# Two pre-norm graph layers: adjacency product, then five gated recurrent steps

A Trainium2 kernel in Tile, and a series of changes to it. Each change is traced through the code, then its result is given.

Sixteen batches are handled as eight pairs, and every adjacency product of a pair is done either directly (`aggregate_plainly`, pairs 0 and 1 of the first layer) or by 26 block products gathered in four PSUM banks (`b1` to `b4`; the first layer takes `pg` tiles in place of `b1` and `b2`). A generator, `prelude`, normalizes a pair, applies the first layer, parks the residual in DRAM (`x1s`) and normalizes again; its pieces are woven into the recurrent steps through `place(k)`. `step` alternates between two pairs in flight: TensorE aggregates and computes gate sums, ScalarE applies sigmoid and tanh, VectorE updates `hT`, and 32×32 transposes with DRAM round trips turn `hT` into the natural layout. Almost every instruction is pinned in program order on its engine by `pin`, and all transfers go through `nc.sync`. Tiles rotate through a fixed number of slots per tag, so a first write waits until every accessor of an earlier tile in that slot is done.

## The reference

~~~python
import numpy as np
import jax
import jax.numpy as jnp
def _softmax(x, axis=-1):
    return jax.nn.softmax(x, axis=axis)
def _gelu(x):
    return jax.nn.gelu(x, approximate=True)
def _silu(x):
    return jax.nn.silu(x)
def _sigmoid(x):
    return jax.nn.sigmoid(x)
def _layernorm(x, axis=-1, eps=1e-5):
    m = jnp.mean(x, axis=axis, keepdims=True)
    v = jnp.var(x, axis=axis, keepdims=True)
    return (x - m) / jnp.sqrt(v + eps)
def _scatter_add(tgt, idx, src, axis=0):
    return tgt.at[idx].add(src)
def _segment_sum(src, seg, n):
    return jax.ops.segment_sum(src, seg, n)
kernel_name = 'mk_adj_preln_d2_adj_128_8f1b4a'
def setup_inputs(seed: int = 0):
    np.random.seed(seed)
    _w = jnp.asarray
    def _rec_inputs():
        import jax
        import jax.numpy as jnp
        _gk = jax.random.key(seed)
        x = 7.22e-05 + 1 * jax.random.normal(jax.random.fold_in(_gk, 1), (16, 1024, 128), jnp.float32)
        _a = jax.random.bernoulli(jax.random.fold_in(_gk, 2), 0.015625, (1024, 1024))
        _a = jnp.logical_or(_a, jnp.eye(1024, dtype=bool))
        _af = _a.astype(jnp.float32)
        _af = _af * jax.random.uniform(jax.random.fold_in(_gk, 3), (1024, 1024), jnp.float32, 0.05, 1)
        adj = _af
        return x, adj
    x, adj = _rec_inputs()
    def _L0_gnn_setup():
        import jax, jax.numpy as jnp
        import numpy as np
        B, N, C_IN, C_OUT = (8, 8192, 128, 128)
        key = jax.random.key(seed)
        k1, k2, k3, k4 = jax.random.split(key, 4)
        stdv = 1.0 / np.sqrt(C_OUT)
        X = jax.random.normal(k1, (B, N, C_IN), dtype=jnp.float32)
        adj = jax.random.uniform(k2, (N, N), dtype=jnp.float32)
        weight = jax.random.uniform(k3, (C_IN, C_OUT), minval=-stdv, maxval=stdv, dtype=jnp.float32)
        bias = jax.random.uniform(k4, (C_OUT,), minval=-stdv, maxval=stdv, dtype=jnp.float32)
        return {'X': X, 'adj': adj, 'weight': weight, 'bias': bias}
    _L0_gnn_all = _L0_gnn_setup()
    _L0_gnn_in = {k: v for k, v in _L0_gnn_all.items() if k in ('weight', 'bias', )}
    del _L0_gnn_all
    def _L1_gnn_setup():
        import jax, jax.numpy as jnp
        import numpy as np
        B, N, D = (32, 1024, 128)
        TIME_STEP = 5
        key = jax.random.key(seed)
        ks = jax.random.split(key, 12)
        s2 = 1.0 / np.sqrt(2 * D)
        s1 = 1.0 / np.sqrt(D)
        return {'input': jax.random.normal(ks[0], (B, N, D), jnp.float32), 'in_matrix': jax.random.uniform(ks[1], (N, N), jnp.float32), 'out_matrix': jax.random.uniform(ks[2], (N, N), jnp.float32), 'w3_w': jax.random.normal(ks[3], (D, 2 * D), jnp.float32) * s2, 'w3_b': jnp.zeros((D,), jnp.float32), 'u3_w': jax.random.normal(ks[4], (D, D), jnp.float32) * s1, 'u3_b': jnp.zeros((D,), jnp.float32), 'w4_w': jax.random.normal(ks[5], (D, 2 * D), jnp.float32) * s2, 'w4_b': jnp.zeros((D,), jnp.float32), 'w5_w': jax.random.normal(ks[6], (D, 2 * D), jnp.float32) * s2, 'w5_b': jnp.zeros((D,), jnp.float32), 'u5_w': jax.random.normal(ks[7], (D, D), jnp.float32) * s1, 'u5_b': jnp.zeros((D,), jnp.float32), 'time_step': TIME_STEP}
    _L1_gnn_all = _L1_gnn_setup()
    _L1_gnn_in = {k: v for k, v in _L1_gnn_all.items() if k in ('w3_w', 'w3_b', 'u3_w', 'u3_b', 'w4_w', 'w4_b', 'w5_w', 'w5_b', 'u5_w', 'u5_b', )}
    del _L1_gnn_all
    return {
        "x": x,
        "adj": adj,
        "L0_gnn_weight": _L0_gnn_in["weight"],
        "L0_gnn_bias": _L0_gnn_in["bias"],
        "L1_gnn_w3_w": _L1_gnn_in["w3_w"],
        "L1_gnn_w3_b": _L1_gnn_in["w3_b"],
        "L1_gnn_u3_w": _L1_gnn_in["u3_w"],
        "L1_gnn_u3_b": _L1_gnn_in["u3_b"],
        "L1_gnn_w4_w": _L1_gnn_in["w4_w"],
        "L1_gnn_w4_b": _L1_gnn_in["w4_b"],
        "L1_gnn_w5_w": _L1_gnn_in["w5_w"],
        "L1_gnn_w5_b": _L1_gnn_in["w5_b"],
        "L1_gnn_u5_w": _L1_gnn_in["u5_w"],
        "L1_gnn_u5_b": _L1_gnn_in["u5_b"],
    }
def reference(x, adj, L0_gnn_weight, L0_gnn_bias, L1_gnn_w3_w, L1_gnn_w3_b, L1_gnn_u3_w, L1_gnn_u3_b, L1_gnn_w4_w, L1_gnn_w4_b, L1_gnn_w5_w, L1_gnn_w5_b, L1_gnn_u5_w, L1_gnn_u5_b):
    import jax
    import jax.numpy as jnp
    def _L0_gnn_ref(X, adj, weight, bias):
        import jax, jax.numpy as jnp
        import numpy as np
        B, N, C_IN, C_OUT = (8, 8192, 128, 128)
        support = jnp.einsum('bnc,co->bno', X, weight)
        out = jnp.einsum('nm,bmo->bno', adj, support)
        return out + bias
    def _L1_gnn_ref(input, in_matrix, out_matrix, w3_w, w3_b, u3_w, u3_b, w4_w, w4_b, w5_w, w5_b, u5_w, u5_b, time_step):
        import jax, jax.numpy as jnp
        import numpy as np
        B, N, D = (32, 1024, 128)
        TIME_STEP = 5
        def step(h, _):
            m_in = jnp.einsum('nm,bmd->bnd', in_matrix, h)
            m_out = jnp.einsum('nm,bmd->bnd', out_matrix, h)
            av = jnp.concatenate([m_in, m_out], axis=-1)
            u3 = h @ u3_w.T + u3_b
            z = jax.nn.sigmoid(av @ w3_w.T + w3_b + u3)
            r = jax.nn.sigmoid(av @ w4_w.T + w4_b + u3)
            hv = jnp.tanh(av @ w5_w.T + w5_b + (r * h @ u5_w.T + u5_b))
            h = (1.0 - z) * h + z * hv
            return (h, None)
        h, _ = jax.lax.scan(step, input, None, length=time_step)
        return h
    h = jnp.maximum(_layernorm(x, axis=-1), 0.0)
    x = x + _L0_gnn_ref(h, adj, L0_gnn_weight, L0_gnn_bias)
    h = jnp.maximum(_layernorm(x, axis=-1), 0.0)
    x = x + _L1_gnn_ref(h, adj, adj, L1_gnn_w3_w, L1_gnn_w3_b, L1_gnn_u3_w, L1_gnn_u3_b, L1_gnn_w4_w, L1_gnn_w4_b, L1_gnn_w5_w, L1_gnn_w5_b, L1_gnn_u5_w, L1_gnn_u5_b, 5)
    return x
_drawn_inputs = setup_inputs
def setup_inputs(seed=0):
    import zlib
    import numpy as np
    out = dict(_drawn_inputs(seed))
    spreads = {'L1_gnn_w3_b': (0.0, 0.1),
     'L1_gnn_u3_b': (0.0, 0.1),
     'L1_gnn_w4_b': (0.0, 0.8),
     'L1_gnn_w5_b': (0.0, 0.1),
     'L1_gnn_u5_b': (0.0, 0.1)}
    factors = {}
    for name, (base, spread) in spreads.items():
        noise = np.random.default_rng([zlib.crc32(name.encode()), seed]).standard_normal(out[name].shape)
        drawn = base * np.exp(spread * noise) if base else spread * noise
        out[name] = jnp.asarray(drawn.astype(out[name].dtype))
    for name, factor in factors.items():
        out[name] = (out[name] * factor).astype(out[name].dtype)
    return out
~~~

## The kernel

This version passes the check below.

~~~python
from contextlib import ExitStack
import concourse.bass as bass
import concourse.tile as tile
from concourse import mybir
from concourse._compat import with_exitstack
from concourse.masks import make_identity
F32 = mybir.dt.float32
AF = mybir.ActivationFunctionType
ALU = mybir.AluOpType
PSUM = bass.MemoryType.PSUM
P = 128
HALF = 512
BLK = 256
STEPS = 5
EPS = 1e-5
SQ = 32
NSQ = P // SQ
W3A, W3B, W4A, W4B, W5A, W5B, U3, U5, WG = range(9)
B3, B4, B5, BU3, BU5 = range(5)
EARLY = (
    ("=p3", "p3"),
    ("=p2", "p2"),
    ("a3", "q3", "+", "q4"),
    ("a9", "p3", "+", "a3"),
    ("a10", "p2", "-", "a3"),
    ("a1", "q1", "-", "q3"),
    ("a7", "p3", "-", "a1"),
    ("a2", "q1", "+", "q2"),
    ("a8", "p2", "+", "a2"),
    ("a4", "q1", "+", "q4"),
    ("=q4", "q4"),
    ("a13", "p4", "+", "a9"),
)
LATE = (
    ("a6 a5", "p23", "+", "q23"),
    ("a15", "p1", "+", "a8"),
    ("a18", "p4", "+", "a15"),
    ("a16", "a18", "-", "a2"),
    ("a17", "a16", "+", "a1"),
    ("=p1", "p1"),
    ("=p4", "p4"),
    ("a19", "q4", "+", "a18"),
    ("a14", "p1", "-", "a7"),
    ("a11", "q2", "+", "a3"),
    ("a12", "a13", "+", "a10"),
)
FORM = {a: i for i, a in enumerate(" ".join(f[0] for f in EARLY + LATE).split())}
PRODUCTS = (
    ("T", "=p3", 1, 0),
    ("U", "=p2", 1, 1),
    ("V", "a9", 2, 0),
    ("W", "a10", 2, 1),
    ("X", "a3", 3, 0),
    ("R", "a7", 1, 0),
    ("S", "a8", 1, 1),
    ("D1", "a4", 4, 0),
    ("D2", "=q4", 4, 0),
    ("O", "a13", 3, 0),
    ("Y", "a1", 1, 0),
    ("Z", "a2", 1, 1),
    ("M", "a5", 2, 0),
    ("N", "a6", 2, 1),
    ("J", "a16", 4, 0),
    ("K", "a17", 1, 0),
    ("L", "a18", 1, 1),
    ("A1", "=p1", 3, 0),
    ("A2", "=p4", 3, 0),
    ("F", "a19", 4, 0),
    ("H", "a14", 1, 0),
    ("I", "a15", 1, 1),
    ("E", "a11", 2, 0),
    ("G", "=q4", 2, 1),
    ("B", "a12", 1, 0),
    ("C", "=p4", 1, 1),
)
RIGHT = {p[0]: i for i, p in enumerate(PRODUCTS)}
OPENS = {"T": 1, "V": 2, "X": 3, "D1": 4, "J": 4, "F": 4}
RIGHT_SUMS = (
    ("N", "R24", "-", "R14"),
    ("Z", "R21", "-", "R24"),
    ("T", "R31", "-", "R34"),
    ("B", "R32", "+", "R33"),
    ("G", "R44", "-", "R34"),
    ("S", "N", "-", "R21"),
    ("t0", "R13", "+", "R14"),
    ("J", "R12", "+", "t0"),
    ("t1", "R23", "+", "R24"),
    ("K", "J", "-", "t1"),
    ("H", "t1", "-", "t0"),
    ("t2", "R31", "+", "R33"),
    ("R", "H", "-", "t2"),
    ("Y", "R", "-", "R12"),
    ("t3", "R12", "+", "R32"),
    ("M", "t3", "-", "R42"),
    ("t4", "K", "+", "B"),
    ("W", "t4", "-", "R22"),
    ("O", "R42", "-", "t4"),
    ("U", "W", "+", "R21"),
    ("X", "W", "m", "R34"),
    ("V", "O", "-", "R34"),
    ("A2", "R41", "-", "O"),
    ("F", "O", "+", "R43"),
    ("L", "t1", "-", "F"),
    ("I", "R14", "-", "L"),
    ("t5", "t1", "-", "R44"),
    ("C", "R43", "-", "t5"),
    ("t6", "R11", "+", "S"),
    ("D1", "t6", "-", "R"),
    ("D2", "A2", "-", "D1"),
)
SINGLES = (("A1", 0, 0), ("E", 1, 1))
ANY, BLOCK, HOLD = range(3)
FREE = (7, 10, 17, 24)
PLAIN = ((0, 0), (1, 1), (0, 1), (1, 0))
UNITS = ((1, 0), (1, 1), (0, 0), (0, 1))
@with_exitstack
def tile_two_gnn_layers(
    ctx: ExitStack,
    tc: tile.TileContext,
    x: bass.AP,
    adjT: bass.AP,
    weights: bass.AP,
    biases: bass.AP,
    gbias: bass.AP,
    out: bass.AP,
):
    nc = tc.nc
    pin = tc.keep_in_program_order
    B, N, D = x.shape
    NC = N // P
    NH = N // HALF
    CH = HALF // P
    NB = N // BLK
    SB = BLK // P
    pairs = B // 2
    const = ctx.enter_context(tc.tile_pool(name="const", bufs=1))
    pre = ctx.enter_context(tc.tile_pool(name="pre", bufs=4))
    nat = ctx.enter_context(tc.tile_pool(name="nat", bufs=4))
    flip = ctx.enter_context(tc.tile_pool(name="flip", bufs=2))
    tr = ctx.enter_context(tc.tile_pool(name="tr", bufs=6))
    agg = ctx.enter_context(tc.tile_pool(name="agg", bufs=1))
    work = ctx.enter_context(tc.tile_pool(name="work", bufs=4))
    small = ctx.enter_context(tc.tile_pool(name="small", bufs=2))
    dram = ctx.enter_context(tc.tile_pool(name="dram", bufs=1, space=bass.MemoryType.DRAM))
    ps_m = ctx.enter_context(tc.tile_pool(name="ps_m", bufs=1, space=PSUM))
    ps_g = ctx.enter_context(tc.tile_pool(name="ps_g", bufs=4, space=PSUM))
    def dma(out, in_):
        pin(nc.sync.dma_start(out=out, in_=in_))
    def by_slots(ap):
        return ap.rearrange("(p c) d -> p c d", c=NC)
    def load_x(b, parts=1):
        xt = pre.tile([P, NC, D], F32, tag="xt", name=f"xt_{b}")
        for k in range(parts):
            cs = bass.ts(k, NC // parts)
            dma(xt[:, cs], by_slots(x[b])[:, cs])
        return xt
    right_op = const.tile([P, len(PRODUCTS), SB, BLK], F32, tag="right", name="right_op")
    forms = const.tile([P, len(FORM), SB, D], F32, tag="forms", name="forms")
    raw = [[None] * NH for _ in range(NB)]
    def load_adj(i, g):
        if g == 0:
            t = nat.tile([P, N], F32, tag="hN", name=f"raw_{i}")
        else:
            first = len(FORM) - (NB - i) * 2 * SB
            t = forms[:, first : first + 2 * SB].rearrange("p s j d -> p (s j d)")
        raw[i][g] = t.rearrange("p (c n) -> p c n", c=SB)
        dma(raw[i][g], adjT[:, bass.ts(i, SB), bass.ts(g, HALF)])
    xts = {0: load_x(0, 2)}
    load_adj(0, 0)
    xts[1] = load_x(1)
    for g in range(NH):
        for i in range(NB):
            if (i, g) != (0, 0):
                load_adj(i, g)
    for b in range(2, 4):
        xts[b] = load_x(b)
    for name, i, j in SINGLES:
        dma(right_op[:, RIGHT[name]], adjT[:, bass.ts(i, SB), bass.ts(j, BLK)])
    gb = const.tile([P, D], F32, tag="gb", name="gb")
    dma(gb, gbias.to_broadcast([P, D]))
    w_sb = const.tile([P, 9, D], F32, tag="w", name="w_sb")
    dma(w_sb, weights)
    b_sb = const.tile([P, 5], F32, tag="b", name="b_sb")
    dma(b_sb, biases)
    mhalf = const.tile([P, NC], F32, tag="mhalf", name="mhalf")
    pin(nc.gpsimd.memset(mhalf, -0.5))
    ident = const.tile([P, P], F32, tag="ident", name="ident")
    make_identity(nc, ident)
    between = {}
    def adj_sums(first, last):
        def operand(name):
            if name in RIGHT:
                return right_op[:, RIGHT[name]]
            if name in between:
                return between[name]
            i, j = int(name[1]) - 1, int(name[2]) - 1
            return raw[i][j // 2][:, :, bass.ts(j % 2, BLK)]
        for dst, a, op, b in RIGHT_SUMS[first:last]:
            if dst not in RIGHT:
                tag = "rz"[len(between) % 2]
                t = work.tile([P, HALF], F32, tag=tag, name=f"between_{dst}")
                between[dst] = t.rearrange("p (c n) -> p c n", c=SB)
            o = operand(dst)
            if op == "+":
                pin(nc.vector.tensor_add(o, operand(a), operand(b)))
            elif op == "-":
                pin(nc.vector.tensor_sub(o, operand(a), operand(b)))
            else:
                pin(
                    nc.vector.scalar_tensor_tensor(
                        o, operand(a), -1.0, operand(b), ALU.mult, ALU.subtract
                    )
                )
    bsum = const.tile([P, 3], F32, tag="bsum", name="bsum")
    def weight_sums():
        for wa, wb in ((W3A, W3B), (W4A, W4B), (W5A, W5B)):
            pin(nc.vector.tensor_add(w_sb[:, wa, :], w_sb[:, wa, :], w_sb[:, wb, :]))
        pin(nc.vector.tensor_sub(w_sb[:, W3A, :], w_sb[:, W3A, :], w_sb[:, W4A, :]))
        for i, (ba, bb) in enumerate(((B3, BU3), (B4, BU3), (B5, BU5))):
            pin(nc.vector.tensor_add(bsum[:, i : i + 1], b_sb[:, ba : ba + 1], b_sb[:, bb : bb + 1]))
    def normalize(dst, src, nm, then, in_halves=False):
        stats, mv, ve, rstd, nmr = {}, {}, {}, {}, {}
        every, first, second = range(NC), range(CH), range(CH, NC)
        def statistics(i, cs):
            if i not in stats:
                stats[i] = small.tile([P, NC, 6], F32, tag="stats", name=f"stats_{nm}{i}")
            for c in cs:
                pin(nc.vector.bn_stats(stats[i][:, c, :], src[i][:, c, :]))
        def scales(i, cs=every):
            if i not in mv:
                mv[i] = small.tile([P, NC, 2], F32, tag="mv", name=f"mv_{nm}{i}")
                ve[i] = small.tile([P, NC], F32, tag="ve", name=f"ve_{nm}{i}")
                rstd[i] = small.tile([P, NC], F32, tag="rstd", name=f"rstd_{nm}{i}")
                nmr[i] = small.tile([P, NC], F32, tag="nmr", name=f"nmr_{nm}{i}")
            for c in cs:
                pin(nc.vector.bn_aggr(mv[i][:, c, :], stats[i][:, c, :]))
            part = slice(cs[0], cs[-1] + 1)
            pin(nc.vector.tensor_scalar_add(ve[i][:, part], mv[i][:, part, 1], EPS))
            pin(nc.gpsimd.tensor_tensor(rstd[i][:, part], ve[i][:, part], mhalf[:, part], ALU.pow))
        def shift(i, cs=every):
            part = slice(cs[0], cs[-1] + 1)
            pin(
                nc.vector.scalar_tensor_tensor(
                    nmr[i][:, part], mv[i][:, part, 0], -1.0, rstd[i][:, part], ALU.mult, ALU.mult
                )
            )
        def relu(i, cs=every):
            for c in cs:
                pin(
                    nc.scalar.activation(
                        dst[i][:, :, c, :],
                        src[i][:, c, :].rearrange("p (a e) -> p a e", e=SQ),
                        AF.Relu,
                        bias=nmr[i][:, c : c + 1],
                        scale=rstd[i][:, c : c + 1],
                    )
                )
        yield ANY
        if in_halves:
            for cs in (first, second):
                statistics(0, cs)
                scales(0, cs)
            shift(0, first)
            relu(0, first)
            statistics(1, first)
            shift(0, second)
            relu(0, second)
            statistics(1, second)
            scales(1)
            shift(1)
            relu(1)
            then(0)
            then(1)
            return
        statistics(0, first)
        yield ANY
        statistics(0, second)
        yield ANY
        scales(0)
        yield ANY
        statistics(1, first)
        yield ANY
        shift(0)
        relu(0, first)
        statistics(1, second)
        yield ANY
        relu(0, second)
        then(0)
        scales(1)
        yield ANY
        shift(1)
        relu(1, first)
        yield ANY
        relu(1, second)
        then(1)
    def make_forms(hN, which):
        def operand(name):
            names = name.split()
            if names[0] in FORM:
                f = forms[:, FORM[names[0]] : FORM[names[0]] + len(names)]
                return f.rearrange("p i s (a e) -> p a (i s) e", e=SQ)
            h, first, last = hN["pq".index(name[0])], int(name[1]), int(name[-1])
            return h[:, :, (first - 1) * SB : last * SB, :]
        def piece(form):
            def run():
                o = operand(form[0])
                if len(form) == 2:
                    pin(nc.scalar.copy(o, operand(form[1])))
                elif form[2] == "+":
                    pin(nc.vector.tensor_add(o, operand(form[1]), operand(form[3])))
                else:
                    pin(nc.vector.tensor_sub(o, operand(form[1]), operand(form[3])))
            return run
        return [piece(f) for f in which]
    def aggregate(hN, nm, place, spare=False):
        banks = {}
        late = make_forms(hN, LATE)
        def halves(bank):
            return banks[bank].rearrange("p (h n) -> p h n", h=2)
        def multiply(k):
            name, form, bank, half = PRODUCTS[k]
            opens = OPENS.get(name)
            if opens:
                if spare and opens < 3:
                    banks[bank] = ps_g.tile([P, HALF], F32, tag="pg", name=f"b{name}_{nm}")
                else:
                    banks[bank] = ps_m.tile([P, HALF], F32, tag=f"b{bank}", name=f"b{name}_{nm}")
            for c in range(SB):
                pin(
                    nc.tensor.matmul(
                        halves(bank)[:, half],
                        forms[:, FORM[form], c, :],
                        right_op[:, RIGHT[name], c, :],
                        start=bool(opens) and c == 0,
                        stop=c == SB - 1,
                        skip_group_check=True,
                    )
                )
        def pair_of(bank, name):
            t = agg.tile([P, 2, BLK], F32, tag="tap", name=f"{name}_{nm}", bufs=4)
            pin(nc.scalar.copy(t, halves(bank)))
            return t
        def one_of(bank, name):
            t = agg.tile([P, BLK], F32, tag=name, name=f"{name}_{nm}")
            pin(nc.scalar.copy(t, halves(bank)[:, 0]))
            return t
        def scratch(name):
            return agg.tile([P, BLK], F32, tag=name, name=f"{name}_{nm}")
        def add(o, a, b):
            pin(nc.vector.tensor_add(o, a, b))
        def sub(o, a, b):
            pin(nc.vector.tensor_sub(o, a, b))
        def both(t):
            return t.unsqueeze(1).to_broadcast([P, 2, BLK])
        mT, m, v = [], {}, {}
        def blocks(i):
            return mT[i].rearrange("p (j n) -> p j n", j=NB)
        def outputs():
            for i in range(2):
                mT.append(agg.tile([P, N], F32, tag="mT", name=f"mT_{nm}_{i}", bufs=2))
                for j in range(NB):
                    m["PQ"[i] + str(j + 1)] = blocks(i)[:, j]
                m["PQ"[i]] = mT[i].rearrange("p (g h n) -> p g h n", g=2, h=2)[:, :, 1, :]
        def follow(n):
            if n == 2:
                v["tu"] = pair_of(1, "tu")
            elif n == 4:
                v["vw"] = pair_of(2, "vw")
            elif n == 5:
                v["x"] = one_of(3, "x")
            elif n == 6:
                outputs()
                v["c"] = scratch("c")
                add(v["c"], v["vw"][:, 0], v["vw"][:, 1])
            elif n == 7:
                v["rs"] = pair_of(1, "rs")
                add(m["P1"], v["tu"][:, 0], v["tu"][:, 1])
                sub(m["P1"], m["P1"], v["c"])
            elif n == 10:
                v["g"] = one_of(3, "g")
            elif n == 11:
                sub(m["Q1"], halves(4)[:, 0], v["rs"][:, 0])
                sub(m["Q1"], m["Q1"], v["rs"][:, 1])
            elif n == 12:
                v["yz"] = pair_of(1, "yz")
                v["o"] = scratch("o")
                sub(v["o"], v["g"], v["c"])
            elif n == 14:
                v["mn"] = pair_of(2, "mn")
                add(m["Q"], v["yz"], both(v["x"]))
            elif n == 15:
                v["j"] = one_of(4, "j")
            elif n == 16:
                v["f"] = scratch("f")
                add(v["f"], v["mn"][:, 0], v["mn"][:, 1])
                sub(v["f"], v["f"], v["x"])
            elif n == 17:
                v["kl"] = pair_of(1, "kl")
                add(m["Q1"], m["Q1"], v["f"])
                sub(m["P3"], v["j"], v["o"])
            elif n == 19:
                add(m["Q3"], v["kl"][:, 0], v["kl"][:, 1])
                sub(m["Q3"], m["Q3"], v["j"])
            elif n == 20:
                sub(m["Q3"], m["Q3"], v["f"])
                add(m["P1"], halves(3)[:, 0], m["P1"])
            elif n == 22:
                v["hi"] = pair_of(1, "hi")
                add(m["Q3"], halves(4)[:, 0], m["Q3"])
            elif n == 24:
                sub(m["P3"], m["P3"], v["hi"][:, 0])
                sub(m["P3"], m["P3"], v["hi"][:, 1])
            elif n == 25:
                sub(m["Q"], halves(2), m["Q"])
            elif n == 26:
                add(m["P"], halves(1), both(v["o"]))
        for k in range(len(PRODUCTS)):
            multiply(k)
            follow(k + 1)
            if k < len(late):
                late[k]()
            place(k + 1)
        return mT
    def aggregate_plainly(hN, nm, place):
        mT = [agg.tile([P, N], F32, tag="mT", name=f"mT_{nm}_{i}", bufs=2) for i in range(2)]
        k = 0
        for g in range(NH):
            for i in range(2):
                bank = ps_g.tile([P, HALF], F32, tag="pg", name=f"pq_{nm}_{i}_{g}")
                for c in range(NC):
                    pin(
                        nc.tensor.matmul(
                            bank,
                            hN[i][:, c, :],
                            raw[c // SB][g][:, c % SB],
                            start=c == 0,
                            stop=c == NC - 1,
                        )
                    )
                    if c == CH - 1:
                        k += 1
                        place(k)
                pin(nc.scalar.copy(mT[i][:, bass.ts(g, HALF)], bank))
                k += 1
                place(k)
        return mT
    def scratch_for(kind, nm):
        scratch = dram.tile([P, N], F32, tag=f"{kind}_{nm}", name=f"{kind}_{nm}")
        return scratch, scratch.rearrange("(a y) (k f) -> k y a f", a=NSQ, k=NSQ)
    def by_blocks(hN, k):
        return hN[bass.ts(k, SQ)].rearrange("y a j e -> y a (j e)")
    def natural_tile(nm, tag="hN"):
        return nat.tile([P, NSQ, NC, SQ], F32, tag=tag, name=f"{tag}_{nm}")
    def squares_of_half(sq, g):
        return sq[:, :, bass.ts(g, CH), :].rearrange("p k j e -> p j k e")
    def transposed_half(hT, g):
        return hT[:, bass.ts(g, HALF)].rearrange("p (j k e) -> p j k e", j=CH, k=NSQ)
    def natural_from(hT, nm):
        stored = {}
        for i in (1, 0):
            sq = flip.tile([P, NSQ, NC, SQ], F32, tag="sq", name=f"sq_{nm}_{i}")
            for g in range(NH):
                pin(nc.vector.transpose(squares_of_half(sq, g), transposed_half(hT[i], g)))
            scratch, stored[i] = scratch_for("fn", f"{nm}_{i}")
            dma(scratch, sq.rearrange("p k j e -> p (k j e)"))
        hN = {}
        for i in (1, 0):
            hN[i] = natural_tile(f"{nm}_{i}")
            for k in range(NSQ):
                dma(by_blocks(hN[i], k), stored[i][k])
        return [hN[0], hN[1]]
    def transposed_from(scratch, nm):
        sq = flip.tile([P, NSQ, NC, SQ], F32, tag="sq", name=f"sqt_{nm}")
        dma(sq.rearrange("p k j e -> p (k j e)"), scratch)
        hT = tr.tile([P, N], F32, tag="hT", name=f"hT_{nm}")
        def squares(g):
            return lambda: pin(nc.vector.transpose(transposed_half(hT, g), squares_of_half(sq, g)))
        return hT, [squares(g) for g in range(NH)]
    parked = {}
    x1s = {}
    begun = set()
    fixed = {}
    todo = []
    background = {"gen": None, "kind": None}
    def proceed():
        background["kind"] = next(background["gen"], None)
    def put(k, *pieces):
        fixed.setdefault(k, []).extend(pieces)
    def place(k):
        for piece in fixed.pop(k, ()):
            piece()
        if k in FREE or k in ("r1", "r3", "z2"):
            if todo and k in (10, 17, 24, "z2"):
                todo.pop(0)()
            elif background["kind"] == ANY:
                proceed()
    def prelude(pair, kept=None):
        both = (2 * pair, 2 * pair + 1)
        for b in both:
            if b not in xts:
                xts[b] = load_x(b)
        xt = [xts.pop(b) for b in both]
        yield ANY
        yield ANY
        while pair % 2 == 0 and pair > 2 and pair - 2 not in begun:
            yield HOLD
        h0 = [natural_tile(f"a{b}", "hP") for b in both]
        if kept is not None:
            slots = [h.rearrange("p a j e -> p (a j e)").rearrange("p (j d) -> p j d", d=D) for h in h0]
            h0 = [s.rearrange("p j (a e) -> p a j e", e=SQ) for s in slots]
        def add_bias(i):
            for c in range(NC):
                pin(nc.gpsimd.tensor_add(xt[i][:, c, :], xt[i][:, c, :], gb))
        yield from normalize(h0, xt, f"a{pair}", add_bias, in_halves=pair == 0)
        background["h"] = h0
        yield BLOCK
        if kept is not None:
            aT = aggregate_plainly(slots, f"a{pair}", place)
        else:
            aT = aggregate(h0, f"a{pair}", background["place"], spare=True)
        for i, g in PLAIN:
            yield ANY
            pt = ps_g.tile([P, CH, D], F32, tag="pg", name=f"po_{both[i]}_{g}")
            for j in range(CH):
                pin(
                    nc.tensor.matmul(
                        pt[:, j, :],
                        aT[i][:, bass.ts(g * CH + j, P)],
                        w_sb[:, WG, :],
                        start=True,
                        stop=True,
                    )
                )
            half = xt[i][:, bass.ts(g, CH), :]
            pin(nc.vector.tensor_add(half, pt, half))
        for i, b in enumerate(both):
            x1s[b] = dram.tile([P, NC, D], F32, tag=f"x1d_{b}", name=f"x1d_{b}")
        hN = [natural_tile(f"b{b}", "hP") for b in both]
        parked[pair] = []
        def park(i):
            scratch, blocks = scratch_for("ft", f"{both[i]}")
            for k in range(NSQ):
                dma(blocks[k], by_blocks(hN[i], k))
            dma(x1s[both[i]], xt[i])
            parked[pair].append((scratch, blocks))
        yield from normalize(hN, xt, f"b{pair}", park)
        if kept is not None:
            kept[pair] = hN
    def preludes(first):
        for pair in range(first, pairs):
            yield from prelude(pair)
    def gates(mT, hT, nm):
        def view(t, u):
            return t[u[0]][:, bass.ts(u[1], HALF)]
        def add(bank, w, moving, start, stop):
            pin(
                nc.tensor.matmul(
                    bank, w_sb[:, w, :], moving, start=start, stop=stop, skip_group_check=True
                )
            )
        banks, rh, z = {}, {}, {}
        for k, u in enumerate(UNITS):
            tag = f"{nm}_{u[0]}{u[1]}"
            pg = ps_g.tile([P, HALF], F32, tag="pg", name=f"pr_{tag}")
            add(pg, W4A, view(mT, u), True, False)
            add(pg, U3, view(hT, u), False, True)
            r = work.tile([P, HALF], F32, tag="r", name=f"r_{tag}")
            pin(nc.scalar.activation(r, pg, AF.Sigmoid, bias=bsum[:, 1:2]))
            pin(nc.vector.tensor_mul(r, r, view(hT, u)))
            banks[u], rh[u] = pg, r
            place(f"r{k}")
        for k, u in enumerate(UNITS):
            add(banks[u], W3A, view(mT, u), False, True)
            t = work.tile([P, HALF], F32, tag="z", name=f"z_{nm}_{u[0]}{u[1]}")
            pin(nc.scalar.activation(t, banks[u], AF.Sigmoid, bias=bsum[:, 0:1]))
            z[u] = t
            place(f"z{k}")
        for u in UNITS:
            tag = f"{nm}_{u[0]}{u[1]}"
            pg = ps_g.tile([P, HALF], F32, tag="pg", name=f"pv_{tag}")
            add(pg, W5A, view(mT, u), True, False)
            add(pg, U5, rh[u], False, True)
            hv = work.tile([P, HALF], F32, tag="hv", name=f"hv_{tag}", bufs=3)
            pin(nc.scalar.activation(hv, pg, AF.Tanh, bias=bsum[:, 2:3]))
            h = view(hT, u)
            pin(nc.vector.tensor_sub(hv, hv, h))
            pin(nc.vector.tensor_mul(hv, hv, z[u]))
            pin(nc.vector.tensor_add(h, h, hv))
    state = {}
    def begin(i, pair, hN):
        state[i] = {"pair": pair, "step": 0, "hN": hN}
    def transposes(i, pair):
        both = {k: transposed_from(parked[pair][k][0], f"{2 * pair + k}") for k in (1, 0)}
        state[i]["next hT"] = [both[k][0] for k in range(2)]
        return both[1][1] + both[0][1]
    GATE_PLACES = ("r0", "r0", "r0", "r1", "r2", "r3", "z0", "z0", "z1", "z2", "z2", "z3")
    def step(i):
        st = state[i]
        pair, n = st["pair"], st["step"]
        nm = f"{pair}_{n}"
        if n == 0:
            st["hT"] = st.pop("next hT")
        hT = st["hT"]
        last = n == STEPS - 1
        final = last and pair == pairs - 1
        follower = pair + 2
        new = None
        if last and follower < pairs:
            for k, piece in zip(("r0", "r1", "r2", "r3"), transposes(i, follower)):
                put(k, piece)
            new = [natural_tile(f"{follower}_{k}", "hP") for k in range(2)]
            for k in (1, 0):
                for q in range(NSQ):
                    dma(by_blocks(new[k], q), parked[follower][k][1][q])
        if final:
            st["x1"] = [load_x1(2 * pair + k) for k in range(2)]
        mT = aggregate(st["hN"], nm, place)
        begun.add(pair)
        if background["kind"] == HOLD:
            proceed()
        other = state[1 - i]
        block = background["kind"] == BLOCK
        following = background["h"] if block else other["hN"] if other["pair"] is not None else None
        if following is not None:
            for k, piece in zip(GATE_PLACES, make_forms(following, EARLY)):
                put(k, piece)
        gates(mT, hT, nm)
        if final:
            finish(pair, hT)
            st["pair"] = None
            return
        for piece in fixed.pop("layout", ()):
            piece()
        hN = natural_from(hT, nm)
        st["step"] += 1
        st["hN"] = hN
        if last:
            for k in range(2):
                todo.extend(output(2 * pair + k, hN[k]))
            if new is not None:
                nxt = st["next hT"]
                begin(i, follower, new)
                state[i]["next hT"] = nxt
            else:
                st["pair"] = None
        if block:
            ops = dict(zip(range(14, 26), make_forms(other["hN"], EARLY)))
            background["place"] = lambda k: ops[k]() if k in ops else None
            proceed()
            for k in range(1, 5):
                put(k, proceed)
    def load_x1(b):
        x1 = pre.tile([P, NC, D], F32, tag="xt", name=f"x1_{b}")
        dma(x1, x1s[b])
        return x1
    def finish(pair, hT):
        x1 = state[pair % 2]["x1"]
        banks = {}
        for k, (i, g) in enumerate(UNITS):
            banks[i, g] = ps_m.tile([P, CH, D], F32, tag=f"b{k + 1}", name=f"pf_{i}_{g}")
            half = x1[i][:, bass.ts(g, CH), :]
            pin(
                nc.tensor.matmul(
                    banks[i, g], ident, half, start=True, stop=False, skip_group_check=True
                )
            )
        for i, g in UNITS:
            for j in range(CH):
                pin(
                    nc.tensor.matmul(
                        banks[i, g][:, j, :],
                        hT[i][:, bass.ts(g * CH + j, P)],
                        ident,
                        start=False,
                        stop=True,
                        skip_group_check=True,
                    )
                )
            half = x1[i][:, bass.ts(g, CH), :]
            pin(nc.scalar.copy(half, banks[i, g]))
            dma(by_slots(out[2 * pair + i])[:, bass.ts(g, CH)], half)
    def output(b, h):
        x1 = load_x1(b)
        def piece(g):
            def run():
                js = bass.ts(g, CH)
                part = x1[:, js, :].rearrange("p j (a e) -> p a j e", e=SQ)
                pin(nc.vector.tensor_add(part, part, h[:, :, js, :]))
                if g == NH - 1:
                    dma(by_slots(out[b]), x1)
            return run
        return [piece(g) for g in range(NH)]
    kept = {}
    one, two = prelude(0, kept), prelude(1, kept)
    def run(gen, n=1):
        for _ in range(n):
            next(gen, None)
    def later(gen, n=1):
        return lambda: run(gen, n)
    run(one, 4)
    put(1, lambda: adj_sums(0, 5))
    put(2, lambda: adj_sums(5, 10))
    put(3, lambda: adj_sums(10, 15))
    put(4, later(two, 5))
    put(5, later(two, 2))
    put(6, later(two, 2))
    put(7, later(two, 2), lambda: adj_sums(15, 19))
    put(8, lambda: adj_sums(19, 23))
    run(one)
    def begin_first():
        begin(0, 0, kept[0])
        early = make_forms(kept[0], EARLY)
        for piece in early[:4]:
            piece()
        put(7, *early[4:8])
        put(8, *early[8:])
        squares = transposes(0, 0)
        put(4, squares[0], squares[1])
        put(5, squares[2], squares[3])
    put(1, later(one, 4))
    put(2, later(one, 2))
    put(3, later(one, 2))
    put(4, later(one, 2), lambda: adj_sums(23, 27))
    put(5, later(one, 2), lambda: adj_sums(27, len(RIGHT_SUMS)))
    put(6, begin_first)
    run(two)
    weight_sums()
    def begin_second():
        begin(1, 1, kept[1])
        put("layout", *transposes(1, 1))
        background["gen"] = preludes(2)
        proceed()
    for k in range(1, 5):
        put(k, later(two))
    for k in range(6, 22, 2):
        put(k, later(two))
    put(22, begin_second)
    state[1] = {"pair": None}
    step(0)
    step(1)
    while any(st["pair"] is not None for st in state.values()):
        for i in range(2):
            if state[i]["pair"] is not None:
                step(i)
    for piece in todo:
        piece()
def kernel(**inputs):
    import numpy as np
    import concourse.bacc as bacc
    from concourse.bass_utils import run_bass_kernel_spmd
    def at(name):
        return np.asarray(inputs[name])
    B, N, D = at("x").shape
    nch = N // P
    adj = at("adj").reshape(P, nch, P, nch)
    mats = []
    for name in ("L1_gnn_w3_w", "L1_gnn_w4_w", "L1_gnn_w5_w"):
        w = at(name)
        mats += [w[:, :D].T, w[:, D:].T]
    mats += [at("L1_gnn_u3_w").T, at("L1_gnn_u5_w").T, at("L0_gnn_weight")]
    cols = [at(f"L1_gnn_{n}_b") for n in ("w3", "w4", "w5", "u3", "u5")]
    laid = {
        "x": at("x"),
        "adjT": adj.transpose(2, 3, 1, 0).reshape(P, nch, N),
        "weights": np.stack(mats, axis=1),
        "biases": np.stack(cols, axis=1),
        "gbias": at("L0_gnn_bias").reshape(1, D),
    }
    nc = bacc.Bacc("TRN2", target_bir_lowering=False, num_devices=1)
    arrays, args = {}, []
    for name, a in laid.items():
        a = np.ascontiguousarray(a)
        arrays[f"in_{name}_dram"] = a
        args.append(nc.dram_tensor(f"in_{name}_dram", a.shape, mybir.dt.from_np(a.dtype), kind="ExternalInput").ap())
    args.append(nc.dram_tensor("out_0_dram", (B, N, D), F32, kind="ExternalOutput").ap())
    with tile.TileContext(nc) as tc:
        tile_two_gnn_layers(tc, *args)
    r = run_bass_kernel_spmd(nc, [arrays], core_ids=[0])
    return r.results[0]["out_0_dram"]
~~~

## The check

Each version is built for the chip and then run in the instruction-level simulator with its race detector on. The run must end, and the outputs must be finite and agree with the reference within bounds. A version can fail by a data race (a PSUM bank conflict among them), a semaphore race, a deadlock, NaN or inf, wrong values, a read of memory that it has not written, or a refusal by the build. The simulator fills memory that was never written with NaN and refuses most reads of bytes that still belong to an earlier tile. Tile gives a tile its slot at its first write; tiles of one tag take their slots in the order in which the code first writes them, while other ready work may be reordered; a deadlock over slots is found when the kernel is built.

## Change 1, to the kernel above

~~~diff
--- before.py
+++ after.py
@@ -269,8 +269,6 @@
             scales(1)
             shift(1)
             relu(1)
-            then(0)
-            then(1)
             return
         statistics(0, first)
         yield ANY
@@ -285,8 +283,8 @@
         statistics(1, second)
         yield ANY
         relu(0, second)
+        scales(1)
         then(0)
-        scales(1)
         yield ANY
         shift(1)
         relu(1, first)
@@ -340,8 +338,8 @@
             t = agg.tile([P, 2, BLK], F32, tag="tap", name=f"{name}_{nm}", bufs=4)
             pin(nc.scalar.copy(t, halves(bank)))
             return t
-        def one_of(bank, name):
-            t = agg.tile([P, BLK], F32, tag=name, name=f"{name}_{nm}")
+        def one_of(bank, name, tag=None):
+            t = agg.tile([P, BLK], F32, tag=tag or name, name=f"{name}_{nm}")
             pin(nc.scalar.copy(t, halves(bank)[:, 0]))
             return t
         def scratch(name):
@@ -378,8 +376,10 @@
                 sub(m["P1"], m["P1"], v["c"])
             elif n == 10:
                 v["g"] = one_of(3, "g")
+            elif n == 9:
+                v["d"] = one_of(4, "d", "j")
             elif n == 11:
-                sub(m["Q1"], halves(4)[:, 0], v["rs"][:, 0])
+                sub(m["Q1"], v["d"], v["rs"][:, 0])
                 sub(m["Q1"], m["Q1"], v["rs"][:, 1])
             elif n == 12:
                 v["yz"] = pair_of(1, "yz")
@@ -477,6 +477,7 @@
             return lambda: pin(nc.vector.transpose(transposed_half(hT, g), squares_of_half(sq, g)))
         return hT, [squares(g) for g in range(NH)]
     parked = {}
+    bias_of = {}
     x1s = {}
     begun = set()
     fixed = {}
@@ -511,7 +512,10 @@
         def add_bias(i):
             for c in range(NC):
                 pin(nc.gpsimd.tensor_add(xt[i][:, c, :], xt[i][:, c, :], gb))
-        yield from normalize(h0, xt, f"a{pair}", add_bias, in_halves=pair == 0)
+        if kept is not None:
+            bias_of[pair] = lambda: [add_bias(i) for i in range(2)]
+        then = add_bias if kept is None else lambda i: None
+        yield from normalize(h0, xt, f"a{pair}", then, in_halves=pair == 0)
         background["h"] = h0
         yield BLOCK
         if kept is not None:
@@ -629,6 +633,8 @@
             finish(pair, hT)
             st["pair"] = None
             return
+        if last and not final:
+            st["x1"] = [load_x1(2 * pair + k) for k in range(2)]
         for piece in fixed.pop("layout", ()):
             piece()
         hN = natural_from(hT, nm)
@@ -636,7 +642,7 @@
         st["hN"] = hN
         if last:
             for k in range(2):
-                todo.extend(output(2 * pair + k, hN[k]))
+                todo.extend(output(2 * pair + k, st["x1"][k], hN[k]))
             if new is not None:
                 nxt = st["next hT"]
                 begin(i, follower, new)
@@ -679,8 +685,7 @@
             half = x1[i][:, bass.ts(g, CH), :]
             pin(nc.scalar.copy(half, banks[i, g]))
             dma(by_slots(out[2 * pair + i])[:, bass.ts(g, CH)], half)
-    def output(b, h):
-        x1 = load_x1(b)
+    def output(b, x1, h):
         def piece(g):
             def run():
                 js = bass.ts(g, CH)
@@ -703,9 +708,9 @@
     put(3, lambda: adj_sums(10, 15))
     put(4, later(two, 5))
     put(5, later(two, 2))
-    put(6, later(two, 2))
+    put(6, later(two, 2), lambda: bias_of[0]())
     put(7, later(two, 2), lambda: adj_sums(15, 19))
-    put(8, lambda: adj_sums(19, 23))
+    put(8, lambda: adj_sums(19, 23), lambda: bias_of[1]())
     run(one)
     def begin_first():
         begin(0, 0, kept[0])
~~~

The change defers pair 0's and 1's `add_bias` to places 6 and 8, copies bank 4 into a `d` tile on tag `j`, moves `scales(1)` before `then(0)`, and loads `x1` before `natural_from`. Two things are to be checked: whether `gb` enters each `xt` once, after its `relu` and before the `pt` addition, and whether the `xt` slots for `load_x1` are freed by earlier-issued work.

`run(one, 4)` issues both `relu` passes of pair 0. `bias_of[0]()` runs at place 6 of that pair's plain aggregation, while its first `tensor_add(half, pt, half)` comes with `later(one, 4)` at place 1 of pair 1's. For pair 1, `later(two, 2)` at place 7 issues `relu(1, second)` and stops at `BLOCK`; place 8 calls `bias_of[1]()`, and its `pt` additions follow its own aggregation. These two pairs have an empty `then`, and later pairs keep `add_bias`, so each `xt` receives `gb` once.

Tag `xt` has four slots. In pair 1's last step two hold batches 8 and 9 of `prelude(4)`, which stays at `HOLD` until pair 2 begins. The others hold pair 0's `x1`, whose four pieces run at places 10, 17, 24 and `z2`, with the stores at 17 and `z2`. `load_x1` is issued after `gates`, so both stores stand ahead of it on `nc.sync`.

The new `d` is read at `n == 11`, before `j` takes the same slot at `n == 15`.

Verdict: it passes the check.

Result: the version passed the check.

## Change 2, on top of change 1

~~~diff
--- before.py
+++ after.py
@@ -164,7 +164,10 @@
             first = len(FORM) - (NB - i) * 2 * SB
             t = forms[:, first : first + 2 * SB].rearrange("p s j d -> p (s j d)")
         raw[i][g] = t.rearrange("p (c n) -> p c n", c=SB)
-        dma(raw[i][g], adjT[:, bass.ts(i, SB), bass.ts(g, HALF)])
+        parts = SB if (i, g) == (0, 0) else 1
+        for k in range(parts):
+            cs = bass.ts(k, SB // parts)
+            dma(raw[i][g][:, cs], adjT[:, bass.ts(i, SB), bass.ts(g, HALF)][:, cs])
     xts = {0: load_x(0, 2)}
     load_adj(0, 0)
     xts[1] = load_x(1)
@@ -212,12 +215,14 @@
                     )
                 )
     bsum = const.tile([P, 3], F32, tag="bsum", name="bsum")
+    nb3 = const.tile([P, 1], F32, tag="nb3", name="nb3")
     def weight_sums():
         for wa, wb in ((W3A, W3B), (W4A, W4B), (W5A, W5B)):
             pin(nc.vector.tensor_add(w_sb[:, wa, :], w_sb[:, wa, :], w_sb[:, wb, :]))
         pin(nc.vector.tensor_sub(w_sb[:, W3A, :], w_sb[:, W3A, :], w_sb[:, W4A, :]))
         for i, (ba, bb) in enumerate(((B3, BU3), (B4, BU3), (B5, BU5))):
             pin(nc.vector.tensor_add(bsum[:, i : i + 1], b_sb[:, ba : ba + 1], b_sb[:, bb : bb + 1]))
+        pin(nc.vector.tensor_scalar_mul(nb3, bsum[:, 0:1], -1.0))
     def normalize(dst, src, nm, then, in_halves=False):
         stats, mv, ve, rstd, nmr = {}, {}, {}, {}, {}
         every, first, second = range(NC), range(CH), range(CH, NC)
@@ -455,20 +460,18 @@
         return sq[:, :, bass.ts(g, CH), :].rearrange("p k j e -> p j k e")
     def transposed_half(hT, g):
         return hT[:, bass.ts(g, HALF)].rearrange("p (j k e) -> p j k e", j=CH, k=NSQ)
-    def natural_from(hT, nm):
-        stored = {}
-        for i in (1, 0):
-            sq = flip.tile([P, NSQ, NC, SQ], F32, tag="sq", name=f"sq_{nm}_{i}")
-            for g in range(NH):
-                pin(nc.vector.transpose(squares_of_half(sq, g), transposed_half(hT[i], g)))
-            scratch, stored[i] = scratch_for("fn", f"{nm}_{i}")
-            dma(scratch, sq.rearrange("p k j e -> p (k j e)"))
-        hN = {}
-        for i in (1, 0):
-            hN[i] = natural_tile(f"{nm}_{i}")
-            for k in range(NSQ):
-                dma(by_blocks(hN[i], k), stored[i][k])
-        return [hN[0], hN[1]]
+    def squares_to_dram(hT, nm):
+        sq = flip.tile([P, NSQ, NC, SQ], F32, tag="sq", name=f"sq_{nm}")
+        for g in range(NH):
+            pin(nc.vector.transpose(squares_of_half(sq, g), transposed_half(hT, g)))
+        scratch, blocks = scratch_for("fn", nm)
+        dma(scratch, sq.rearrange("p k j e -> p (k j e)"))
+        return blocks
+    def natural_from(blocks, nm):
+        hN = natural_tile(nm)
+        for k in range(NSQ):
+            dma(by_blocks(hN, k), blocks[k])
+        return hN
     def transposed_from(scratch, nm):
         sq = flip.tile([P, NSQ, NC, SQ], F32, tag="sq", name=f"sqt_{nm}")
         dma(sq.rearrange("p k j e -> p (k j e)"), scratch)
@@ -491,7 +494,7 @@
         for piece in fixed.pop(k, ()):
             piece()
         if k in FREE or k in ("r1", "r3", "z2"):
-            if todo and k in (10, 17, 24, "z2"):
+            if todo and k in (17, 24, "r3", "z2"):
                 todo.pop(0)()
             elif background["kind"] == ANY:
                 proceed()
@@ -553,7 +556,7 @@
     def preludes(first):
         for pair in range(first, pairs):
             yield from prelude(pair)
-    def gates(mT, hT, nm):
+    def gates(mT, hT, nm, then):
         def view(t, u):
             return t[u[0]][:, bass.ts(u[1], HALF)]
         def add(bank, w, moving, start, stop):
@@ -575,21 +578,25 @@
             place(f"r{k}")
         for k, u in enumerate(UNITS):
             add(banks[u], W3A, view(mT, u), False, True)
-            t = work.tile([P, HALF], F32, tag="z", name=f"z_{nm}_{u[0]}{u[1]}")
-            pin(nc.scalar.activation(t, banks[u], AF.Sigmoid, bias=bsum[:, 0:1]))
-            z[u] = t
+            tag, h = f"{nm}_{u[0]}{u[1]}", view(hT, u)
+            z[u] = work.tile([P, HALF], F32, tag="z", name=f"z_{tag}")
+            pin(nc.scalar.activation(z[u], banks[u], AF.Sigmoid, bias=bsum[:, 0:1]))
+            rest = work.tile([P, HALF], F32, tag="rest", name=f"rest_{tag}", bufs=2)
+            pin(nc.scalar.activation(rest, banks[u], AF.Sigmoid, bias=nb3, scale=-1.0))
+            pin(nc.vector.tensor_mul(h, h, rest))
             place(f"z{k}")
-        for u in UNITS:
+        for k, u in enumerate(UNITS):
             tag = f"{nm}_{u[0]}{u[1]}"
             pg = ps_g.tile([P, HALF], F32, tag="pg", name=f"pv_{tag}")
             add(pg, W5A, view(mT, u), True, False)
             add(pg, U5, rh[u], False, True)
-            hv = work.tile([P, HALF], F32, tag="hv", name=f"hv_{tag}", bufs=3)
+            hv = work.tile([P, HALF], F32, tag="hv", name=f"hv_{tag}", bufs=2)
             pin(nc.scalar.activation(hv, pg, AF.Tanh, bias=bsum[:, 2:3]))
             h = view(hT, u)
-            pin(nc.vector.tensor_sub(hv, hv, h))
             pin(nc.vector.tensor_mul(hv, hv, z[u]))
             pin(nc.vector.tensor_add(h, h, hv))
+            if k % NH == NH - 1:
+                then(u[0])
     state = {}
     def begin(i, pair, hN):
         state[i] = {"pair": pair, "step": 0, "hN": hN}
@@ -628,18 +635,23 @@
         if following is not None:
             for k, piece in zip(GATE_PLACES, make_forms(following, EARLY)):
                 put(k, piece)
-        gates(mT, hT, nm)
+        stored = {}
+        def turn(k):
+            if final:
+                return
+            if last and k == 1:
+                st["x1"] = [load_x1(2 * pair + k) for k in range(2)]
+            stored[k] = squares_to_dram(hT[k], f"{nm}_{k}")
+        gates(mT, hT, nm, turn)
         if final:
             finish(pair, hT)
             st["pair"] = None
             return
-        if last and not final:
-            st["x1"] = [load_x1(2 * pair + k) for k in range(2)]
         for piece in fixed.pop("layout", ()):
             piece()
-        hN = natural_from(hT, nm)
+        hN = {k: natural_from(stored[k], f"{nm}_{k}") for k in (1, 0)}
         st["step"] += 1
-        st["hN"] = hN
+        st["hN"] = [hN[k] for k in range(2)]
         if last:
             for k in range(2):
                 todo.extend(output(2 * pair + k, st["x1"][k], hN[k]))
~~~

The change splits the first adjacency load, forms the update as `h*rest + z*hv` with `rest` from a negated sigmoid, and moves the `sq` transposes and `x1` loads into `gates` through `turn`. Two things are to be checked: whether both `sq` slots are released before `squares_to_dram` first writes them, including around the `layout` pieces, and whether every reader of the old `h` precedes its in-place scaling.

At place 22 of the first step `transposes(1, 1)` loads both `sq` slots, and their readers wait under "layout", popped after `gates`. `turn(1)` inside `gates` now issues the transpose that first writes a new `sq`, pinned on Vector ahead of those readers. Two of two slots are held by tiles read later, which is a deadlock over slots. As for old `h`, the `U3` matmul and `tensor_mul(r, r, view(hT, u))` are both in the `r` loop, ahead of the scaling.

An earlier obstacle is space. Per partition, unpadded, `const` takes 83,524 bytes, `pre` 16,384, `nat` 32,768, `flip` 8,192, `tr` 24,576 and `agg` 22,528. `work` now takes 8,192 for `r`, 8,192 for `z`, 4,096 for `rest` and 4,096 for `hv`. The sum is 212,548.

The Trainium skill's page "SBUF — State Buffer" gives about 208 KiB usable, 212,992 bytes. No more than 444 remain, and `small` needs 2 × (192+64+32+32+32) = 704. Pools are placed within `tile_two_gnn_layers`; slots are given out when the `TileContext` closes, so `small` is refused first.

Verdict: the build refuses it.

Result: the version was refused by the build.

~~~text
ValueError: Not enough space for pool "small" with 0.6875 kb per partition, max_allocated=0 in MemoryType.SB. There was 0.21875 kb per partition left
  Pool allocated at kernel.py:143
  line 794, in kernel: tile_two_gnn_layers(tc, *args)
~~~

## Change 3, on top of change 1

~~~diff
--- before.py
+++ after.py
@@ -164,7 +164,10 @@
             first = len(FORM) - (NB - i) * 2 * SB
             t = forms[:, first : first + 2 * SB].rearrange("p s j d -> p (s j d)")
         raw[i][g] = t.rearrange("p (c n) -> p c n", c=SB)
-        dma(raw[i][g], adjT[:, bass.ts(i, SB), bass.ts(g, HALF)])
+        parts = SB if (i, g) == (0, 0) else 1
+        for k in range(parts):
+            cs = bass.ts(k, SB // parts)
+            dma(raw[i][g][:, cs], adjT[:, bass.ts(i, SB), bass.ts(g, HALF)][:, cs])
     xts = {0: load_x(0, 2)}
     load_adj(0, 0)
     xts[1] = load_x(1)
@@ -620,6 +623,8 @@
             st["x1"] = [load_x1(2 * pair + k) for k in range(2)]
         mT = aggregate(st["hN"], nm, place)
         begun.add(pair)
+        if last and not final:
+            st["x1"] = [load_x1(2 * pair + k) for k in range(2)]
         if background["kind"] == HOLD:
             proceed()
         other = state[1 - i]
~~~

The change splits the first adjacency load into `SB` transfers and adds a second pair of `load_x1` calls, right after `aggregate`, on each non-final last step. Two things are to be checked: whether four `xt` slots can serve both sets of `x1` tiles beside the prelude's tiles and pending `todo` pieces, and whether the split transfers together cover all of `raw[0][0]`.

The tiles loaded after `aggregate` have one accessor, their own load, because `st["x1"]` is overwritten after `gates` before `output` uses it. Such a tile gives its slot back when its load is done. The tightest point is pair 1's last step: two of four `xt` slots hold batches 8 and 9 of `prelude(4)`, which is at `HOLD`, and the other two hold pair 0's `x1`. The pieces at places 10, 17 and 24 have been issued by the end of `aggregate`, so batch 0's store at 17 frees one slot. Both unread loads pass through it, one after the other.

Inside `gates` the piece at `z2` issues batch 1's store and frees a second slot. The loads after `gates` then find two slots, all released by work ahead of them on `nc.sync`.

For `(0, 0)`, `parts` is `SB`, 2, and `bass.ts(k, 1)` selects row 0, then row 1, on both sides. `raw[0][0]` is [128, 2, 512], so the two transfers of 512 columns per partition write it whole.

Verdict: it passes the check.

Result: the version passed the check.

## Change 4, on top of change 3

~~~diff
--- before.py
+++ after.py
@@ -623,8 +623,6 @@
             st["x1"] = [load_x1(2 * pair + k) for k in range(2)]
         mT = aggregate(st["hN"], nm, place)
         begun.add(pair)
-        if last and not final:
-            st["x1"] = [load_x1(2 * pair + k) for k in range(2)]
         if background["kind"] == HOLD:
             proceed()
         other = state[1 - i]
~~~

The change removes the `load_x1` calls right after `aggregate`, leaving the pair issued after `gates` on each non-final last step. Two things are to be checked: whether `st["x1"]` is set for the right pair on every path that reaches `output`, and whether the other pair's `todo` pieces have been issued early enough to free the `xt` slots these loads need.

`output` is reached under `if last:`, after the `if final:` branch has returned, so `last and not final` holds there. Under that same condition the remaining lines set `st["x1"]` to `load_x1(2 * pair + k)` for k = 0 and 1, just after `gates`. `todo.extend` hands these tiles over before `begin` replaces `state[i]`, and `st` is still the old dictionary. Pair 7 sets its own before `aggregate` and ends in `finish`.

For slots, the tight step is pair 1's last. `prelude(4)`, at `HOLD`, keeps batches 8 and 9 in two of the four `xt` slots, and pair 0's `x1` tiles fill the other two. Their pieces run at places 10, 17, 24 and `z2` of this step: batch 0 is stored at 17, batch 1 at `z2`. `z2` lies inside `gates`, so both stores precede the two loads in the pinned order of `nc.sync`. Pair 3 meets the same counts with batches 12 and 13, and by pair 4's last step the preludes have ended and hold no slot.

Verdict: it passes the check.

Result: the version passed the check.

## Change 5, on top of change 3

~~~diff
--- before.py
+++ after.py
@@ -215,12 +215,14 @@
                     )
                 )
     bsum = const.tile([P, 3], F32, tag="bsum", name="bsum")
+    nb3 = const.tile([P, 1], F32, tag="nb3", name="nb3")
     def weight_sums():
         for wa, wb in ((W3A, W3B), (W4A, W4B), (W5A, W5B)):
             pin(nc.vector.tensor_add(w_sb[:, wa, :], w_sb[:, wa, :], w_sb[:, wb, :]))
         pin(nc.vector.tensor_sub(w_sb[:, W3A, :], w_sb[:, W3A, :], w_sb[:, W4A, :]))
         for i, (ba, bb) in enumerate(((B3, BU3), (B4, BU3), (B5, BU5))):
             pin(nc.vector.tensor_add(bsum[:, i : i + 1], b_sb[:, ba : ba + 1], b_sb[:, bb : bb + 1]))
+        pin(nc.vector.tensor_scalar_mul(nb3, bsum[:, 0:1], -1.0))
     def normalize(dst, src, nm, then, in_halves=False):
         stats, mv, ve, rstd, nmr = {}, {}, {}, {}, {}
         every, first, second = range(NC), range(CH), range(CH, NC)
@@ -458,20 +460,18 @@
         return sq[:, :, bass.ts(g, CH), :].rearrange("p k j e -> p j k e")
     def transposed_half(hT, g):
         return hT[:, bass.ts(g, HALF)].rearrange("p (j k e) -> p j k e", j=CH, k=NSQ)
-    def natural_from(hT, nm):
-        stored = {}
-        for i in (1, 0):
-            sq = flip.tile([P, NSQ, NC, SQ], F32, tag="sq", name=f"sq_{nm}_{i}")
-            for g in range(NH):
-                pin(nc.vector.transpose(squares_of_half(sq, g), transposed_half(hT[i], g)))
-            scratch, stored[i] = scratch_for("fn", f"{nm}_{i}")
-            dma(scratch, sq.rearrange("p k j e -> p (k j e)"))
-        hN = {}
-        for i in (1, 0):
-            hN[i] = natural_tile(f"{nm}_{i}")
-            for k in range(NSQ):
-                dma(by_blocks(hN[i], k), stored[i][k])
-        return [hN[0], hN[1]]
+    def squares_to_dram(hT, nm):
+        sq = flip.tile([P, NSQ, NC, SQ], F32, tag="sq", name=f"sq_{nm}")
+        for g in range(NH):
+            pin(nc.vector.transpose(squares_of_half(sq, g), transposed_half(hT, g)))
+        scratch, blocks = scratch_for("fn", nm)
+        dma(scratch, sq.rearrange("p k j e -> p (k j e)"))
+        return blocks
+    def natural_from(blocks, nm):
+        hN = natural_tile(nm)
+        for k in range(NSQ):
+            dma(by_blocks(hN, k), blocks[k])
+        return hN
     def transposed_from(scratch, nm):
         sq = flip.tile([P, NSQ, NC, SQ], F32, tag="sq", name=f"sqt_{nm}")
         dma(sq.rearrange("p k j e -> p (k j e)"), scratch)
@@ -494,7 +494,7 @@
         for piece in fixed.pop(k, ()):
             piece()
         if k in FREE or k in ("r1", "r3", "z2"):
-            if todo and k in (10, 17, 24, "z2"):
+            if todo and k in (17, 24, "r3", "z2"):
                 todo.pop(0)()
             elif background["kind"] == ANY:
                 proceed()
@@ -556,7 +556,7 @@
     def preludes(first):
         for pair in range(first, pairs):
             yield from prelude(pair)
-    def gates(mT, hT, nm):
+    def gates(mT, hT, nm, then):
         def view(t, u):
             return t[u[0]][:, bass.ts(u[1], HALF)]
         def add(bank, w, moving, start, stop):
@@ -578,21 +578,25 @@
             place(f"r{k}")
         for k, u in enumerate(UNITS):
             add(banks[u], W3A, view(mT, u), False, True)
-            t = work.tile([P, HALF], F32, tag="z", name=f"z_{nm}_{u[0]}{u[1]}")
-            pin(nc.scalar.activation(t, banks[u], AF.Sigmoid, bias=bsum[:, 0:1]))
-            z[u] = t
+            tag, h = f"{nm}_{u[0]}{u[1]}", view(hT, u)
+            z[u] = work.tile([P, HALF], F32, tag="z", name=f"z_{tag}")
+            pin(nc.scalar.activation(z[u], banks[u], AF.Sigmoid, bias=bsum[:, 0:1]))
+            rest = work.tile([P, HALF], F32, tag="rest", name=f"rest_{tag}", bufs=2)
+            pin(nc.scalar.activation(rest, banks[u], AF.Sigmoid, bias=nb3, scale=-1.0))
+            pin(nc.vector.tensor_mul(h, h, rest))
             place(f"z{k}")
-        for u in UNITS:
+        for k, u in enumerate(UNITS):
             tag = f"{nm}_{u[0]}{u[1]}"
             pg = ps_g.tile([P, HALF], F32, tag="pg", name=f"pv_{tag}")
             add(pg, W5A, view(mT, u), True, False)
             add(pg, U5, rh[u], False, True)
-            hv = work.tile([P, HALF], F32, tag="hv", name=f"hv_{tag}", bufs=3)
+            hv = work.tile([P, HALF], F32, tag="hv", name=f"hv_{tag}", bufs=2)
             pin(nc.scalar.activation(hv, pg, AF.Tanh, bias=bsum[:, 2:3]))
             h = view(hT, u)
-            pin(nc.vector.tensor_sub(hv, hv, h))
             pin(nc.vector.tensor_mul(hv, hv, z[u]))
             pin(nc.vector.tensor_add(h, h, hv))
+            if k % NH == NH - 1:
+                then(u[0])
     state = {}
     def begin(i, pair, hN):
         state[i] = {"pair": pair, "step": 0, "hN": hN}
@@ -623,8 +627,6 @@
             st["x1"] = [load_x1(2 * pair + k) for k in range(2)]
         mT = aggregate(st["hN"], nm, place)
         begun.add(pair)
-        if last and not final:
-            st["x1"] = [load_x1(2 * pair + k) for k in range(2)]
         if background["kind"] == HOLD:
             proceed()
         other = state[1 - i]
@@ -633,18 +635,23 @@
         if following is not None:
             for k, piece in zip(GATE_PLACES, make_forms(following, EARLY)):
                 put(k, piece)
-        gates(mT, hT, nm)
+        stored = {}
+        def turn(k):
+            if final:
+                return
+            if last and k == 1:
+                st["x1"] = [load_x1(2 * pair + k) for k in range(2)]
+            stored[k] = squares_to_dram(hT[k], f"{nm}_{k}")
+        gates(mT, hT, nm, turn)
         if final:
             finish(pair, hT)
             st["pair"] = None
             return
-        if last and not final:
-            st["x1"] = [load_x1(2 * pair + k) for k in range(2)]
         for piece in fixed.pop("layout", ()):
             piece()
-        hN = natural_from(hT, nm)
+        hN = {k: natural_from(stored[k], f"{nm}_{k}") for k in (1, 0)}
         st["step"] += 1
-        st["hN"] = hN
+        st["hN"] = [hN[k] for k in range(2)]
         if last:
             for k in range(2):
                 todo.extend(output(2 * pair + k, st["x1"][k], hN[k]))
@@ -737,7 +744,8 @@
     weight_sums()
     def begin_second():
         begin(1, 1, kept[1])
-        put("layout", *transposes(1, 1))
+        for k, piece in zip(("r0", "r1", "r2", "r3"), transposes(1, 1)):
+            put(k, piece)
         background["gen"] = preludes(2)
         proceed()
     for k in range(1, 5):
~~~

The change rewrites the update as `h*rest + z*hv`, keeps one pair of `x1` loads, issued with the `sq` transposes through `turn` inside `gates`, and moves pair 1's `transposes` pieces to `r0`–`r3`. Two things are to be checked: whether both `sq` slots are released before `squares_to_dram` writes them, and whether the `xt` slots for `load_x1` are freed by work issued before `turn`.

`transposes(1, 1)` loads both `sq` slots at place 22 of the first step, and its four Vector pieces go to `r0`–`r3`, in the first loop of `gates`. `turn` runs in the third loop, so both slots are released by earlier work. For `xt`, the pieces now run at 17, 24, `r3` and `z2`; the stores fall at 24 and `z2`, before `turn(1)` issues `load_x1`. Both places hold.

The diff also adds memory. `rest` takes two slots of 2,048 bytes per partition, `hv` gives one back, and `nb3` adds 4 bytes. Unpadded, `const` is 83,524, `pre` 16,384, `nat` 32,768, `flip` 8,192, `tr` 24,576, `agg` 22,528 and `work` 8,192 + 8,192 + 4,096 + 4,096 = 24,576. Together that is 212,548 bytes.

The Trainium skill's page "SBUF — State Buffer" puts the usable part of a partition at about 208 KiB, 212,992 bytes. `small` is the last SBUF pool opened and needs two slots of 192+64+32+32+32 bytes, 704, where no more than 444 remain. It cannot be placed.

Verdict: the build refuses it.

Result: the version was refused by the build.

~~~text
ValueError: Not enough space for pool "small" with 0.6875 kb per partition, max_allocated=0 in MemoryType.SB. There was 0.21875 kb per partition left
  Pool allocated at kernel.py:143
  line 795, in kernel: tile_two_gnn_layers(tc, *args)
~~~
